# A change to a kernel

A Trainium2 kernel in raw Bass. Each change is traced through the code before it is run; then its result is given, and at the end why.

## The inputs

From the reference program:

~~~python
kernel_name = 'mk_recurrent_d1_jaxref_r8_8d5eb6'
~~~

The reference program's inputs, by name, type and shape:

~~~text
L0_attn_hidden_states: float32 [2, 1024, 512]
L0_attn_W_in: float32 [2048, 512]
L0_attn_conv_w: float32 [1024, 4]
L0_attn_conv_b: float32 [1024]
L0_attn_W_x: float32 [64, 1024]
L0_attn_W_dt: float32 [1024, 32]
L0_attn_b_dt: float32 [1024]
L0_attn_A_log: float32 [1024, 16]
L0_attn_D: float32 [1024]
L0_attn_W_out: float32 [512, 1024]
L0_ffn_gate_w: float32 [512, 8]
L0_ffn_expert_w: float32 [8, 512, 512]
~~~

## The kernel

This version passes the check below. Parts that the changes do not touch are left out, as marked.

~~~python
from contextlib import ExitStack
import concourse.bass as bass
from concourse import mybir
F32 = mybir.dt.float32
I32 = mybir.dt.int32
ALU = mybir.AluOpType
ACT = mybir.ActivationFunctionType
AX_X = mybir.AxisListType.X
P = 128
BATCH, SEQ, H = 2, 1024, 512
D_IN, N, K, R, E = 1024, 16, 4, 32, 8
TOK = BATCH * SEQ
TC = 512
NCH = TOK // TC
PER_ROW = SEQ // TC
NT = D_IN // P
HK = H // P
TT = TC // P
NG = 4
NQ = N // NG
CH = P // NG
NR = P // CH
UNITS = NR * NQ
# ... lines 24 to 28 left out
QUADS = NQ * TILES
RING = 4
REP = 16 * NR
RT = SEQ // P
SLOTS = 2 * RT + E - 1
ROWS = SLOTS * P
# ... lines 35 to 41 stand in the diff
    return SLOT_STEPS.get(NT * (c % PER_ROW) + t, (None, None))
def early_x(c, t):
# ... lines 44 to 48 left out
def on_pool(m):
    return m % NQ in POOL_QUADS.get(m // NQ % (PER_ROW * NT), ())
def dve_pairs(m):
    return m - pool_pairs(m)
def kept_states(m):
    c, rest = divmod(m, NQ * NT)
    kept = 2 * NQ * NT * ((c + 1) // 2)
    return kept + (2 * rest if c % PER_ROW < PER_ROW - 1 else 0)
def scan_moe(nc, x, wx_in, wg_in, wdt_in, wxp, wring, gate_w, means, a_log, conv_w, conv_b, d_skip,
             token_ids, route_consts, bc_dram, rep_rows, xn_rows, xnT_rows, order, slot_rows, s_rows, out):
    with ExitStack() as ctx:
# ... lines 60 to 63 left out
        def sem(name):
            return ctx.enter_context(nc.semaphore(name))
        xnT = sb("xnT", 2, HK, TC)
        w_out = sb("w_out", NT, H)
        drive = sb("drive", RING, NR, TC)
        rep = sb("rep", 2, NR, 2, TC)
# ... lines 70 to 80 left out
        b_all, c_all = sb("b_all", NQ, TC), sb("c_all", NQ, TC)
# ... lines 82 to 93 left out
        a_neg = sb("a_neg", NT * UNITS)
        cw, cb, dsk = sb("cw", NT * K), sb("cb", NT), sb("dsk", NT)
        ident = sb("ident", P)
# ... lines 97 to 104 left out
        ident_i, stats, mv = spare[0][:, 0:P], spare[1][:, 0:96], spare[1][:, 96:128]
        stats, mv = stats.rearrange("p (k f) -> p k f", f=6), mv.rearrange("p (k f) -> p k f", f=2)
        nv, nl, nr, nt_, m1 = (spare[1][:, 128 + 16 * k:144 + 16 * k] for k in range(5))
        logit, rank, cmp_ = (spare[2][:, 128 * k:128 * (k + 1)].rearrange("p (t e) -> p t e", e=E) for k in range(3))
        first, both, pos = (spare[0][:, 128 * k:128 * (k + 1)].rearrange("p (t e) -> p t e", e=E) for k in (1, 2, 3))
# ... lines 110 to 113 left out
        before, ones, slot_no = consts[:, 0:P], consts[:, P:2 * P], consts[:, 2 * P:2 * P + SLOTS]
        r1, r2, e1, e2, e_no = (spare[3][:, lo:lo + n] for lo, n in ((288, 16), (304, 16), (320, 16), (336, 16), (352, BATCH * SLOTS)))
        logit_T, past = res, res[:, 0:BATCH * SLOTS * E].rearrange("p (b j e) -> p b j e", j=SLOTS, e=E)
        x_in = rep[:, :, :, :, :].rearrange("p a r k t -> p (a r k) t")
        x_w = drive[:, 0:2, :, :].rearrange("p s r t -> p (s r) t")
        later_xnT = xy[:, 1, :, :].rearrange("p (c k) t -> p c k t", k=HK)
        second = [x_slot[:, :], xT_slot[:, :, :].rearrange("p k m -> p (k m)"), y_slot[:, :], res[:, :]]
        sc = ps("sc_ps", NR, TC)
        y_ps, x_ps, dt_ps, f_ps = ps("y_ps", TC), ps("x_ps", TC), ps("dt_ps", TC), ps("f_ps", TC)
        def x_bank(j):
            return (x_ps[:, :], sc[:, 2, :], sc[:, 3, :])[j % 3] if j < NT else x_ps[:, :]
        def padded(j):
            if j >= NT or j % 3 == 0:
                return x_pad[:, :]
            return drive[:, 1 + j % 3, 0:2, :].rearrange("p r t -> p (r t)")[:, 0:TC + K - 1]
        def out_bank(c, i):
            if c < NCH - 1:
                return x_ps[:, :] if i % 2 == 0 else f_ps[:, :]
            return (x_ps[:, :], dt_ps[:, :], f_ps[:, :], sc[:, 0, :])[i]
        def gate_bank(c, t):
            return x_ps if t == NT - 1 and c < NCH - 1 else dt_ps
        def residual(c, i):
            return w_ring[:, 1, i, :] if c < NCH - 1 else b_all[:, i, :]
        def xn_part(c, h):
# ... lines 138 to 143 stand in the diff
        s_wdt = sem("s_wdt")
        s_dtu = sem("s_dtu")
        s_wr = [sem(f"s_wr{s}") for s in range(2)]
# ... lines 147 to 153 stand in the diff
        s_res = [sem(f"s_res{c}") for c in range(NCH)]
        s_out = [sem(f"s_out{i}") for i in range(TT)]
        id_zero, id_ok = sem("id_zero"), sem("id_ok")
        stack_ok = sem("stack_ok")
        a_exp, a_ok = sem("a_exp"), sem("a_ok")
        dve_link, act_link = sem("dve_link"), sem("act_link")
# ... lines 160 to 162 left out
        lgT_mm, lgT_ok, lg_mm = sem("lgT_mm"), sem("lgT_ok"), sem("lg_mm")
        lg_d, lg_e = sem("lg_d"), sem("lg_e")
        pick_ok, pos_mm = sem("pick_ok"), sem("pos_mm")
        slot_ok, prob_ok = sem("slot_ok"), sem("prob_ok")
        tok_zero = sem("tok_zero")
        s_zero, s_xn = sem("s_zero"), sem("s_xn")
        s_scat, s_list = [sem(f"s_scat{b}") for b in range(BATCH)], sem("s_list")
# ... lines 170 to 192 left out
        x_t = x.rearrange("(n p) h -> n p h", p=P)
# ... lines 194 to 196 left out
        def column(t, q, r):
            return t * UNITS + q * NR + r
        def low_done(eng, m):
            if on_pool(m):
                eng.wait_ge(pool_ok, pool_pairs(m + 1))
# ... lines 202 to 216 stand in the diff
                             (cw[:, :], conv_w), (cb[:, :], conv_b), (dsk[:, :], d_skip),
                             (mean_w[0:SSM, :], means), (tok_ids[:, :], token_ids),
                             (consts[:, :], route_consts)):
                sp.dma_start(dst, src).then_inc(s_const, 16)
            for g in range(1, NCH):
                for i in range(TT):
                    sp.dma_start(x_in[:, g * TT + i, :], x_t[g * TT + i]).then_inc(s_x[g], 16)
# ... lines 224 to 235 left out
            for b in range(BATCH):
                sp.dma_start(order[b].rearrange("(p j) o -> p (j o)", p=P),
                             slot_tok[:, SLOTS * b:SLOTS * (b + 1)]).then_inc(s_zero, 16)
            for k in range(16):
                sp.wait_ge(xn_ok, k + 1)
                sp.dma_start(xn_rows[P * k:P * (k + 1), :], x_in[:, k, :]).then_inc(s_xn, 16)
# ... lines 242 to 244 left out
            def load_order(b):
                sp.wait_ge(s_scat[b], 16 * 2 * RT)
# ... lines 247 to 249 left out
            def load_expert(b, j):
# ... lines 251 to 254 left out
                row = sp.value_load(e_row[0:1, SLOTS * b + j:SLOTS * b + j + 1], min_val=0, max_val=P * (E - 1))
# ... lines 256 to 260 left out
            def spread(k):
                sp.wait_ge(s_dtu, 16 * (k + 1))
                if k >= 2:
                    sp.wait_ge(decay_ok, UNITS * (k - 1))
                    drives_done(sp, NQ * (k - 1))
# ... lines 266 to 272 stand in the diff
            def spread_rows(c, q, k, dst, done):
                rows = bc_dram[c, k:k + N, :].rearrange("(o g q) t -> q o g t", o=1, q=NQ)[q]
                sp.dma_start(dst[:, q, :], rows.broadcast_to([CH, NG, TC])).then_inc(done[q], 16)
            def spread_b(c, q):
                if q == 0:
                    sp.wait_ge(s_bc0, 16 * (c + 1))
                if c:
                    drives_done(sp, NQ * (NT * c - 1) + q + 1)
                spread_rows(c, q, 0, b_all, s_b)
            def spread_c(c, q):
                if c:
                    m = NQ * (NT * c - 1) + q
# ... lines 285 to 296 left out
            def load_residual(c):
                rows = x[TC * c:TC * (c + 1), :].rearrange("(i p) h -> p i h", p=P)
                if c == NCH - 1:
                    drives_done(sp, QUADS)
                    sp.dma_start(b_all[:, :, :], rows).then_inc(s_res[c], 16)
# ... lines 302 to 304 left out
                sp.dma_start(w_ring[:, 1, :, :], rows).then_inc(s_res[c], 16)
# ... lines 306 to 313 left out
            for n in range(TILES):
# ... lines 315 to 317 left out
                if n == 3:
                    for half in range(2):
                        sp.dma_start(w_out[:, HK * half:HK * (half + 1), :], wring[E + half]).then_inc(s_wo, 16)
# ... lines 321 to 371 left out
        def _(pool):
            pool.memset(ident_i[:, :], 0.0).then_inc(id_zero, 1)
            pool.wait_ge(id_zero, 1)
            pool.affine_select(out=ident[:, :], in_=ident_i[:, :], compare_op=ALU.not_equal, fill=1.0, base=0,
                               pattern=[[-1, P]], channel_multiplier=1).then_inc(id_ok, 1)
            pool.memset(slot_tok[:, :], 0).then_inc(tok_zero, 1)
            def put_in_order(b, lo, hi):
                for k in range(RT * b + lo, RT * b + hi):
                    for row in (row1, row2):
# ... lines 381 to 388 stand in the diff
            def gather_slot(b, j):
                if j is None:
# ... lines 391 to 400 left out
            def gather_pairs(c, lo, hi):
                b = c // PER_ROW
                if lo == 0:
# ... lines 404 to 406 left out
                for i in range(lo, hi):
# ... lines 408 to 413 left out
            def drives(m):
# ... lines 415 to 424 left out
                pool.tensor_tensor(drive[:, m % RING, :, :], rep[:, n % 2, :, 1, :],
                                   b_all[:, q:q + 1, :].broadcast_to([P, NR, TC]), ALU.mult).then_inc(drive_ok, 1)
            def low_products(m):
# ... lines 428 to 431 left out
                pool.wait_ge(scan_ok, NR * m + 2)
# ... lines 433 to 436 left out
                pool.tensor_tensor(drive[:, m % RING, 0:2, :], drive[:, m % RING, 0:2, :],
                                   c_all[:, q:q + 1, :].broadcast_to([P, 2, TC]), ALU.mult).then_inc(pool_ok, 1)
# ... lines 439 to 445 left out
            for n in range(TILES):
# ... lines 447 to 450 left out
                added = c - 1 if (c and even and t == 1) or (not even and t == NT - 1) else None
                drives(NQ * n + 2)
# ... lines 453 to 468 stand in the diff
                put_in_order(*puts_at(n, 2))
                if added is not None:
# ... lines 471 to 473 left out
                drives(NQ * n + 5)
                low_products(NQ * n + 3)
# ... lines 476 to 485 left out
                add_residual(NCH - 1, i)
        @block.scalar
# ... lines 488 to 494 stand in the diff
                ins.then_inc(act_link, 1)
                act.wait_ge(act_link, links[0])
            def copy_transposed(tiles):
                for k in tiles:
                    act.wait_ge(tr_mm, k + 1)
                    c, j = divmod(k, TT)
                    to = xnT[:, c, :, :] if c < 2 else later_xnT[:, c - 2, :, :]
                    act.copy(to[:, :, P * j:P * (j + 1)],
                             sc[:, k % 2, :].rearrange("p (k t) -> p k t", k=HK)).then_inc(tr_ev, 1)
            def copy_x(j):
                c, t = divmod(j, NT)
                kept = j - 2 if j < NT else j
                if kept > 0:
                    act.wait_ge(conv_ok, kept)
                    act.wait_ge(halo_ok, kept)
                pad = halo[:, t, :] if c % PER_ROW else no_halo[:, :]
                act.activation(padded(j)[:, 0:K - 1], pad, ACT.Copy).then_inc(pad_ok, 1)
                act.wait_ge(x_mm, j + 1)
                act.copy(padded(j)[:, K - 1:], x_bank(j)).then_inc(x_ev, 1)
                act.wait_ge(pad_ok, j + 1)
                act.wait_ge(x_ev, j + 1)
                act.activation(x_bank(j), padded(j)[:, 0:TC], ACT.Identity, scale=cw[:, t * K:t * K + 1],
                               bias=cb[:, t:t + 1]).then_inc(tap_ok, 1)
                act.activation(halo[:, t, :], padded(j)[:, TC:TC + K - 1], ACT.Copy).then_inc(halo_ok, 1)
            def silu_x(j):
                c, t = divmod(j, NT)
                act.wait_ge(conv_ok, j + 1)
                act.activation(xy[:, c % 2, t, :], xy[:, c % 2, t, :], ACT.Silu).then_inc(x_ok, 1)
            act.wait_ge(ln_v, 1)
            link(act.activation(nl[:, 0:TT], nv[:, 0:TT], ACT.Ln))
            act.activation(nr[:, 0:TT], nl[:, 0:TT], ACT.Exp, scale=-0.5).then_inc(ln_r, 1)
            act.wait_ge(s_const, 16 * 9)
            act.activation(a_neg[:, :], a_neg[:, :], ACT.Exp).then_inc(a_exp, 1)
            copy_transposed(range(TT))
            copy_x(0)
            copy_x(1)
            act.wait_ge(ln_v, 2)
            link(act.activation(nl[:, TT:], nv[:, TT:], ACT.Ln))
            act.activation(nr[:, TT:], nl[:, TT:], ACT.Exp, scale=-0.5).then_inc(ln_r, 1)
            act.preload_act_table_set(SILU)
# ... lines 535 to 544 stand in the diff
                if k:
                    act.wait_ge(dt_ok, k)
                act.activation(t_e[:, :], dt_ps[:, :], ACT.Abs).then_inc(abs_ok, 1)
                act.wait_ge(abs_ok, k + 1)
                act.activation(t_e[:, :], t_e[:, :], ACT.Exp, scale=-1.0).then_inc(exp_ok, 1)
# ... lines 550 to 552 left out
            def keep_dt(k):
# ... lines 554 to 556 left out
                act.copy(dt, dt_ps[:, :]).then_inc(dt_cp, 1)
            def keep_states(m, h):
                n, q = divmod(m, NQ)
# ... lines 560 to 562 left out
                lo = column(t, q, 2 * h)
                if h == 0 and on_pool(m):
                    last = drive[:, m % RING, 0:2, TC - 1]
                else:
                    last = sc[:, 2 * h:2 * h + 2, TC - 1]
                act.activation(state[:, lo:lo + 2], last, ACT.Copy).then_inc(state_ok, 1)
            def decays(m, h):
                n, q = divmod(m, NQ)
                if n >= TILES:
                    return
                t = n % NT
                if m:
                    if h:
                        act.wait_ge(high_ok, m)
                    elif on_pool(m - 1):
                        act.wait_ge(scan_ok, NR * (m - 1) + 2)
                    else:
                        act.wait_ge(low_ok, dve_pairs(m))
# ... lines 581 to 588 stand in the diff
                                   scale=a_neg[:, lo:lo + 1]).then_inc(decay_ok, 1)
            def copy_slot_T(b, j):
# ... lines 591 to 598 left out
                act.copy(xT_slot[:, :, :], f_ps[:, :].rearrange("p (k t) -> p k t", k=HK)).then_inc(xt_ev, 1)
            def copy_slot_y(b, j):
# ... lines 601 to 608 left out
                act.copy(y_slot[:, :], f_ps[:, :]).then_inc(f_ev, 1)
# ... lines 610 to 615 left out
            def copy_out(c, i):
# ... lines 617 to 619 left out
                act.copy(moe[:, i, :], x_ps[:, :]).then_inc(s_ev, 1)
# ... lines 621 to 630 left out
            def diagonal(n):
                if n:
                    act.wait_ge(skip_mm, n)
                act.activation(diag[:, :], ident[:, :], ACT.Copy, scale=dsk[:, n % NT:n % NT + 1]).then_inc(diag_ok, 1)
# ... lines 635 to 647 left out
            def silu_moe(c, lo, hi):
                act.wait_ge(comb_ok, TT * c + hi)
                act.activation(moe[:, lo:hi, :], moe[:, lo:hi, :], ACT.Silu).then_inc(moe_ok, hi - lo)
# ... lines 651 to 655 left out
            def rms_root(c):
                act.wait_ge(mean_mm, c + 1)
                link(act.activation(t_w[0:SSM, :], x_ps[0:SSM, :], ACT.Ln, bias=eps[0:SSM, 0:1]))
                act.activation(t_w[0:SSM, :], t_w[0:SSM, :], ACT.Exp, scale=-0.5).then_inc(ssm_r, 1)
# ... lines 660 to 673 stand in the diff
                b, even = c // PER_ROW, c % PER_ROW == 0
                first_slot, second_slot = slots_at(c, t)
                left_slot = slots_at((n - 1) // NT, (n - 1) % NT)[1] if n else None
# ... lines 677 to 683 stand in the diff
                    keep_dt(n + 1)
                copy_slot_y(b, left_slot)
# ... lines 686 to 693 left out
                decays(m + 1, 0)
                if early is not None:
                    copy_x(NT * (c + 1) + early)
                decays(m + 1, 1)
# ... lines 698 to 702 left out
                decays(m + 2, 0)
# ... lines 704 to 730 left out
                elif n + 2 < TILES:
                    softplus(n + 2)
                decays(m + 4, 0)
# ... lines 734 to 738 left out
        def _(dve):
            links = [0]
            def link(ins):
                links[0] += 1
                ins.then_inc(dve_link, 1)
                dve.wait_ge(dve_link, links[0])
            def newton(v, r, t):
                link(dve.tensor_tensor(t, v, r, ALU.mult))
                link(dve.tensor_tensor(t, t, r, ALU.mult))
                link(dve.tensor_scalar(t, t, -0.5, 1.5, ALU.mult, ALU.add))
                link(dve.tensor_tensor(r, r, t, ALU.mult))
            dve.memset(dt_in[:, :], 1.0).then_inc(dve_link, 1)
# ... lines 751 to 764 stand in the diff
                dve.wait_ge(dve_link, links[0])
                dve.tensor_scalar(nv[:, lo:hi], mv[:, lo:hi, 1], LN_EPS, None, ALU.add).then_inc(ln_v, 1)
            def normalise(tiles):
                for k in tiles:
                    dve.tensor_scalar(x_in[:, k, :], x_in[:, k, :], mv[:, k, 0:1], nr[:, k:k + 1],
                                      ALU.subtract, ALU.mult).then_inc(xn_ok, 1)
# ... lines 771 to 777 stand in the diff
            link(dve.tensor_reduce(stack[:, :], ident[:, :].rearrange("p (c g) -> p c g", g=NG), AX_X, ALU.add))
# ... lines 779 to 785 stand in the diff
                    dve.wait_ge(lg_mm, 1)
                    link(dve.tensor_copy(logit[:, :, :].rearrange(per_chunk, j=TT),
                                         sc[:, 3, :].rearrange("p (j c f) -> p c j f", c=NCH, f=CH)[:, :, :, 0:E]))
                    link(dve.tensor_reduce(m1, logit[:, :, :], AX_X, ALU.max))
                    link(dve.memset(rank[:, :, :], 0.0))
                for e in range(lo, hi):
                    if e:
                        dve.tensor_tensor(cmp_[:, :, 0:e], logit[:, :, e:e + 1].broadcast_to([P, 16, e]),
                                          logit[:, :, 0:e], ALU.is_gt).then_inc(dve_link, 1)
                        links[0] += 1
                    dve.tensor_tensor(cmp_[:, :, e:E], logit[:, :, e:e + 1].broadcast_to([P, 16, E - e]),
                                      logit[:, :, e:E], ALU.is_ge).then_inc(dve_link, 1)
                    links[0] += 1
                    dve.wait_ge(dve_link, links[0])
                    link(dve.tensor_tensor(rank[:, :, :], rank[:, :, :], cmp_[:, :, :], ALU.add))
                if hi < E:
                    return
                link(dve.tensor_tensor(logit[:, :, :], logit[:, :, :],
                                       m1.rearrange("p (t o) -> p t o", o=1).broadcast_to([P, 16, E]),
                                       ALU.subtract))
                dve.sem_inc(lg_d, 1)
                link(dve.tensor_scalar(first[:, :, :], rank[:, :, :], 1.0, None, ALU.is_le))
                link(dve.tensor_scalar(both[:, :, :], rank[:, :, :], 2.0, None, ALU.is_le))
# ... lines 809 to 816 stand in the diff
                    link(dve.tensor_tensor(ah[:, :, j, :], ah[:, :, j - 1, :], in_tile[:, :, j - 1, :], ALU.add))
                link(dve.tensor_tensor(count[:, :, :], ah[:, :, RT - 1, :], in_tile[:, :, RT - 1, :], ALU.add))
                link(dve.tensor_scalar(tiles[:, :, :], count[:, :, :], 0.0, None, ALU.is_gt))
                for j in range(1, RT):
# ... lines 821 to 823 left out
                for e in range(1, E):
                    link(dve.tensor_tensor(tile0[:, :, e], tile0[:, :, e - 1], tiles[:, :, e - 1], ALU.add))
                link(dve.tensor_tensor(tile1[:, :, :], tile0[:, :, :], tiles[:, :, :], ALU.add))
                link(dve.tensor_tensor(pos[:, :, :], ahead[:, :, :], earlier, ALU.add))
                for b in range(BATCH):
                    link(dve.scalar_tensor_tensor(out=pos[:, RT * b:RT * (b + 1), :],
                                                  in0=tile0[:, b:b + 1, :].broadcast_to([P, RT, E]), scalar=float(P),
                                                  in1=pos[:, RT * b:RT * (b + 1), :], op0=ALU.mult, op1=ALU.add))
                link(dve.tensor_tensor(both[:, :, :], both[:, :, :], first[:, :, :], ALU.subtract))
                for pick, r, row in ((first, r1, row1), (both, r2, row2)):
                    link(dve.tensor_tensor(sel[:, :, :], pick[:, :, :], pos[:, :, :], ALU.mult))
                    link(dve.tensor_reduce(r, sel[:, :, :], AX_X, ALU.add))
                    link(dve.tensor_copy(row[:, :], r))
                for b in range(BATCH):
                    link(dve.tensor_tensor(past[:, b, :, :], tile1[:, b:b + 1, :].broadcast_to([P, SLOTS, E]),
# ... lines 839 to 843 left out
                dve.sem_inc(slot_ok, 1)
            def route_weights():
                dve.wait_ge(lg_e, 1)
                for pick, e_sum in ((first, e1), (both, e2)):
                    link(dve.tensor_tensor(sel[:, :, :], pick[:, :, :], logit[:, :, :], ALU.mult))
                    link(dve.tensor_reduce(e_sum, sel[:, :, :], AX_X, ALU.add))
                link(dve.tensor_tensor(r1, e1, e2, ALU.add))
                link(dve.reciprocal(r1, r1))
                link(dve.tensor_tensor(p1[:, :], e1, r1, ALU.mult))
                dve.tensor_tensor(p2[:, :], e2, r1, ALU.mult).then_inc(prob_ok, 1)
            def convolve(j):
                c, t = divmod(j, NT)
                dve.wait_ge(tap_ok, j + 1)
                if c == 1:
                    dve.wait_ge(s_stage, 16 * (NCH - 2))
                    dve.wait_ge(lgT_mm, 1)
                if c >= 2:
                    dve.wait_ge(o_mm, TT * (c - 1))
                for k in range(1, K):
                    tap = dve.scalar_tensor_tensor(out=x_bank(j) if k < K - 1 else xy[:, c % 2, t, :], in0=padded(j)[:, k:k + TC],
                                                   scalar=cw[:, t * K + k:t * K + k + 1], in1=x_bank(j),
                                                   op0=ALU.mult, op1=ALU.add)
                    if k < K - 1:
# ... lines 867 to 880 stand in the diff
                dve.wait_ge(ln_ok, k + 1)
                link(dve.scalar_tensor_tensor(out=dt_ps[:, :], in0=dt_ps[:, :], scalar=0.0, in1=t_e[:, :],
                                              op0=ALU.max, op1=ALU.add))
                link(dve.scalar_tensor_tensor(out=dt_ps[:, :], in0=t_w[:, :], scalar=-1.0, in1=dt_ps[:, :],
                                              op0=ALU.add, op1=ALU.subtract))
                dve.tensor_tensor(dt_ps[:, :], t_l[:, :], dt_ps[:, :], ALU.subtract).then_inc(sp_ok, 1)
                dve.wait_ge(sp_ok, k + 1)
                dve.wait_ge(x_ok, k + 1)
                if k:
                    dve.wait_ge(s_dtu, 16 * k)
                dve.tensor_tensor(u, dt_ps[:, :], xy[:, c % 2, t, :], ALU.mult).then_inc(dt_ok, 1)
# ... lines 892 to 898 stand in the diff
                    dve.wait_ge(state_ok, kept_states(m - NQ * NT) + h + 1)
                for r in (2 * h, 2 * h + 1):
                    lo = column(t, q, r)
                    to = drive[:, m % RING, r, :] if h == 0 and on_pool(m) else sc[:, r, :]
                    dve.wait_ge(decay_ok, NR * m + r + 1)
                    dve.tensor_tensor_scan(to, sc[:, r, :], drive[:, m % RING, r, :],
                                           state[:, lo:lo + 1] if follows else 0.0,
                                           ALU.mult, ALU.add).then_inc(scan_ok, 1)
            def products(m, h):
                n, q = divmod(m, NQ)
                c, t = divmod(n, NT)
                dve.wait_ge(scan_ok, NR * m + 2 * h + 2)
                if t == 0:
                    dve.wait_ge(s_c[q], 16 * (c + 1))
                dve.tensor_tensor(drive[:, m % RING, 2 * h:2 * h + 2, :], sc[:, 2 * h:2 * h + 2, :],
                                  c_all[:, q:q + 1, :].broadcast_to([P, 2, TC]),
                                  ALU.mult).then_inc(high_ok if h else low_ok, 1)
            def low(m):
                scans(m, 0)
                if not on_pool(m):
                    products(m, 0)
            def high(m):
                scans(m, 1)
                products(m, 1)
            def gate_tile(n):
                c, t = divmod(n, NT)
                dve.wait_ge(sum_ok, NQ * (n + 1))
                dve.wait_ge(g_ok, n + 1)
                dve.tensor_tensor(xy[:, c % 2, t, :], y_ps[:, :], gate[:, :], ALU.mult).then_inc(gated, 1)
            def combine(c):
                for i in range(TT):
                    k = TT * c + i
                    dve.wait_ge(scaled, k + 1)
                    dve.scalar_tensor_tensor(out=moe[:, i, :], in0=second[i], scalar=p2[:, k:k + 1], in1=moe[:, i, :],
                                             op0=ALU.mult, op1=ALU.add).then_inc(comb_ok, 1)
            def out_tile(c, i):
# ... lines 935 to 940 left out
                dve.tensor_tensor(moe[:, i, :], s_part, moe[:, i, :], ALU.mult).then_inc(o_mul, 1)
            def rms(c):
                dve.wait_ge(ssm_r, c + 1)
                r, mean, tmp = t_w[0:SSM, :], x_ps[0:SSM, :], t_l[0:SSM, :]
                link(dve.scalar_tensor_tensor(out=mean, in0=mean, scalar=RMS_EPS, in1=r, op0=ALU.add, op1=ALU.mult))
                link(dve.tensor_tensor(mean, mean, r, ALU.mult))
                link(dve.scalar_tensor_tensor(out=tmp, in0=mean, scalar=-3.0, in1=r, op0=ALU.add, op1=ALU.mult))
                if c:
                    dve.wait_ge(s_bc0, 16 * c)
# ... lines 950 to 966 stand in the diff
                early, late = early_x(c, t), late_x(c, t)
                chunk_end = t == NT - 1 and c < NCH - 1
# ... lines 969 to 978 stand in the diff
                    step_sizes(n + 1)
                low(m + 1)
                if early is not None:
                    convolve(NT * (c + 1) + early)
                if after_odd and t == 2:
                    out_tile(c - 1, 3)
                high(m + 1)
                low(m + 2)
                if after_odd and t == 1:
                    out_tile(c - 1, 0)
                high(m + 2)
                if late is not None:
                    convolve(NT * (c + 1) + late)
# ... lines 992 to 996 left out
                low(m + 3)
# ... lines 998 to 1014 left out
        def _(pe):
            pe.wait_ge(id_ok, 1)
            def transposes(tiles):
                for k in tiles:
                    pe.wait_ge(xn_ok, k + 1)
                    if k >= 2:
                        pe.wait_ge(tr_ev, k - 1)
                    for h in range(HK):
                        last = pe.transpose(sc[:, k % 2, P * h:P * (h + 1)], x_in[:, k, P * h:P * (h + 1)],
                                            ident[:, :])
                    last.then_inc(tr_mm, 1)
            def router_logits():
                for h in range(HK):
                    for c in range(NCH):
                        last = pe.matmul(f_ps[CH * c:CH * (c + 1), :], w_gate[:, h, :],
                                         xn_part(c, h), start=(h == 0), stop=(h == HK - 1))
                last.then_inc(lgT_mm, 1)
            def turn_logits():
                pe.wait_ge(lgT_ok, 1)
                for j in range(TT):
                    last = pe.transpose(sc[:, 3, P * j:P * (j + 1)], logit_T[:, P * j:P * (j + 1)], ident[:, :])
                last.then_inc(lg_mm, 1)
# ... lines 1037 to 1043 stand in the diff
                c, t = divmod(j, NT)
                for h in range(HK):
                    last = pe.matmul(x_bank(j), w(h), xnT[:, c % 2, h, :],
                                     start=(h == 0), stop=(h == HK - 1))
                last.then_inc(x_mm, 1)
            def next_x(j):
# ... lines 1050 to 1052 left out
                if t == 0:
# ... lines 1054 to 1058 left out
                    elif c >= 2:
                        pe.wait_ge(o_mul, TT * (c - 1))
                project_x(j, lambda h: w_x[:, h, :])
            def add_ssm(c, t):
                pe.wait_ge(x_ok, NT * c + t + 1)
                mm = pe.matmul(dt_ps[0:SSM, :], w_ssm[:, t, :], xy[:, c % 2, t, :], start=(t == 0), stop=(t == NT - 1))
                if t == NT - 1:
                    mm.then_inc(ssm_mm, 1)
            def means_of(c):
                pe.wait_ge(sq_ok, c + 1)
                pe.wait_ge(x_ok, NT * (c + 1))
                pe.matmul(x_ps[0:SSM, :], mean_w[0:SSM, :], t_e[0:SSM, :], start=True, stop=True).then_inc(mean_mm, 1)
            def step_sizes(k):
                c, t = divmod(k, NT)
                if t == 0:
                    pe.wait_ge(dtin_ok, c + 1)
                if k:
                    pe.wait_ge(dt_ok, k)
                    pe.wait_ge(dt_cp, k)
                if k >= 2:
                    pe.wait_ge(g_ok, k - 1)
                pe.wait_ge(s_wdt, 16)
                pe.matmul(dt_ps[:, :], w_dt[:, t, :], dt_in[:, :], start=True, stop=True).then_inc(dt_mm, 1)
# ... lines 1082 to 1095 left out
            def turn_slot(b, j):
# ... lines 1097 to 1104 left out
                for h in range(HK):
                    last = pe.transpose(f_ps[:, P * h:P * (h + 1)], x_slot[:, P * h:P * (h + 1)], ident[:, :])
                last.then_inc(xt_mm, 1)
            def expert(b, j):
# ... lines 1109 to 1114 left out
                for h in range(HK):
                    last = pe.matmul(f_ps[:, :], xT_slot[:, h, :], w_ring[:, j % 2, h, :],
                                     start=(h == 0), stop=(h == HK - 1))
                last.then_inc(f_mm, 1)
            def skip(n):
# ... lines 1120 to 1123 left out
                pe.matmul(y_ps[:, :], diag[:, :], xy[:, c % 2, t, :], start=True, stop=False).then_inc(skip_mm, 1)
            def sums(m):
                low_done(pe, m)
                pe.wait_ge(high_ok, m + 1)
                for r in range(NR):
                    last = pe.matmul(y_ps[CH * r:CH * (r + 1), :], stack[:, :], drive[:, m % RING, r, :],
                                     start=False, stop=(m % NQ == NQ - 1))
                last.then_inc(sum_ok, 1)
            def out_tile(c, i, lo=0, hi=NT):
# ... lines 1133 to 1135 left out
                pe.wait_ge(gated, NT * c + hi)
# ... lines 1137 to 1148 left out
                elif lo == 0:
                    if i == 0:
                        pe.wait_ge(s_ev, TT * (b + 1))
                    elif i == 1:
                        pe.wait_ge(g_ok, TILES)
                    elif i == 2:
# ... lines 1155 to 1158 left out
                for t in range(lo, hi):
                    last = pe.matmul(bank, xy[:, c % 2, t, P * i:P * (i + 1)], w_out[:, t, :],
                                     start=(t == 0), stop=(t == NT - 1))
                if hi == NT:
                    last.then_inc(o_mm, 1)
            transposes(range(TT))
            pe.wait_ge(s_const, 16 * 9)
            pe.wait_ge(s_xw, 16)
            pe.wait_ge(tr_ev, TT)
            for t in range(NT):
                if t >= 3:
# ... lines 1170 to 1187 stand in the diff
                m = NQ * n
                b, even = c // PER_ROW, c % PER_ROW == 0
# ... lines 1190 to 1193 left out
                if chunk_end:
                    step_sizes(n + 1)
# ... lines 1196 to 1253 left out
    for lo, count in ((0, R), (R, N), (R + N, N)):
# ... lines 1255 to 1293 left out
~~~

## The check

Each version is built for the chip and then run in the instruction-level simulator with its race detector on. The run must end, and the outputs must be finite and agree with the reference within bounds. A version can fail by a data race, a semaphore race, a deadlock, NaN or inf, wrong values, a read of memory that it has not written, or a refusal by the build. The simulator fills memory that was never written with NaN and refuses most reads of bytes that still belong to an earlier tile.

## Change 1, to the kernel above

~~~diff
--- before.py
+++ after.py
@@ -35,7 +35,6 @@
 POOL_QUADS = {k: (0, 1, 2) if 1 < k < 14 else () for k in range(16)}
 SLOT_STEPS = {2: (None, 0), 3: (1, 2), 4: (3, 4), 5: (5, 6), 6: (7, 8), 7: (9, 10),
               8: (11, 12), 9: (13, 14), 10: (15, 16), 11: (17, 18), 12: (19, 20), 13: (21, 22)}
-TURNS = {2: range(4, 6), 3: range(6, 8), 4: range(8, 10), 5: range(10, 12), 6: range(12, 14), 7: range(14, 16)}
 EARLY_X = {3: 1, 4: 3, 5: 5, 6: 7}
 LATE_X = {2: 0, 3: 2, 4: 4, 5: 6}
 def slots_at(c, t):
@@ -138,6 +137,7 @@
             return xnT[:, c, h, :] if c < 2 else later_xnT[:, c - 2, h, :]
         first_ok = sem("first_ok")
         s_const = sem("s_const")
+        s_x0 = [sem(f"s_x0_{i}") for i in range(TT)]
         s_x = [sem(f"s_x{g}") for g in range(NCH)]
         s_xw = sem("s_xw")
         s_wx, s_wg = sem("s_wx"), sem("s_wg")
@@ -147,7 +147,7 @@
         s_bc0 = sem("s_bc0")
         s_b = [sem(f"s_b{q}") for q in range(NQ)]
         s_c = [sem(f"s_c{q}") for q in range(NQ)]
-        s_rep = [sem(f"s_rep{a}") for a in range(2)]
+        s_rep = [[sem(f"s_rep{a}_{h}") for h in range(2)] for a in range(2)]
         s_wo = sem("s_wo")
         s_stage, s_xnT = sem("s_stage"), sem("s_xnT")
         s_ev, s_keep, s_s = sem("s_ev"), sem("s_keep"), sem("s_s")
@@ -202,15 +202,16 @@
             else:
                 eng.wait_ge(low_ok, dve_pairs(m + 1))
         def drives_done(eng, count):
-            eng.wait_ge(first_ok, 1)
+            eng.wait_ge(first_ok, 2)
             if count > 1:
                 eng.wait_ge(drive_ok, count - 1)
         def rep_landed(eng, k):
-            eng.wait_ge(s_rep[k % 2], REP * (k // 2 + 1))
+            for h in range(2):
+                eng.wait_ge(s_rep[k % 2][h], REP // 2 * (k // 2 + 1))
         @block.sync
         def _(sp):
             for i in range(TT // 2):
-                sp.dma_start(x_in[:, i, :], x_t[i]).then_inc(s_x[0], 16)
+                sp.dma_start(x_in[:, i, :], x_t[i]).then_inc(s_x0[i], 16)
             sp.dma_start(x_w[:, :, :].rearrange("p t (k m) -> p t k m", k=HK),
                          wx_in.rearrange("t p k m -> p t k m")).then_inc(s_xw, 16)
             for dst, src in ((a_neg[:, :], a_log), (w_ssm[:, :, :], wxp), (w_gate[:, :, :], gate_w),
@@ -266,7 +267,7 @@
                 for r in range(NR):
                     rows = rep_rows[k % 2, CH * r:CH * (r + 1), :].rearrange("c (o f) -> c o f", o=1)
                     sp.dma_start(rep[:, k % 2, r, :, :].rearrange("p k t -> p (k t)"),
-                                 rows.broadcast_to([CH, NG, 2 * TC])).then_inc(s_rep[k % 2], 16)
+                                 rows.broadcast_to([CH, NG, 2 * TC])).then_inc(s_rep[k % 2][r // 2], 16)
             def store_rows(c):
                 sp.wait_ge(dtin_ok, c + 1)
                 sp.dma_start(bc_dram[c], dt_in[R:R + 2 * N, :]).then_inc(s_bc0, 16)
@@ -381,8 +382,10 @@
                         pool.indirect_dma_start(order[b][:, :], bass.IndirectOffsetOnAxis(ap=row[:, k:k + 1], axis=0),
                                                 tok_ids[:, k:k + 1], None).then_inc(s_scat[b], 16)
             def puts_at(n, q):
-                if n < 2:
-                    return 0, NQ * n + q, NQ * n + q + 1
+                if n == 0:
+                    return 0, (0, 0, 1, 3)[q], (0, 1, 3, 4)[q]
+                if n == 1:
+                    return 0, NQ + q, NQ + q + 1
                 if n < 6 and q in (0, 2):
                     return 1, 2 * (n - 2) + q // 2, 2 * (n - 2) + q // 2 + 1
                 return 0, 0, 0
@@ -453,16 +456,16 @@
                 low_products(NQ * n)
                 if after_odd or after_even:
                     gather_pairs(c - 1, 0, 2)
-                if n == 0:
-                    pool.wait_ge(slot_ok, 1)
-                    pool.wait_ge(s_const, 16 * 9)
-                    pool.wait_ge(s_zero, 16 * BATCH)
                 put_in_order(*puts_at(n, 0))
                 gather_slot(b, second_slot)
                 drives(NQ * n + 3)
                 low_products(NQ * n + 1)
                 if after_odd or after_even:
                     gather_pairs(c - 1, 2, TT)
+                if n == 0:
+                    pool.wait_ge(slot_ok, 1)
+                    pool.wait_ge(s_const, 16 * 9)
+                    pool.wait_ge(s_zero, 16 * BATCH)
                 put_in_order(*puts_at(n, 1))
                 drives(NQ * n + 4)
                 low_products(NQ * n + 2)
@@ -488,7 +491,7 @@
         def _(act):
             links = [0]
             for i in range(TT // 2, TT):
-                act.dma_start(x_in[:, i, :], x_t[i]).then_inc(s_x[0], 16)
+                act.dma_start(x_in[:, i, :], x_t[i]).then_inc(s_x0[i], 16)
             act.preload_act_table_set(LNEXP)
             def link(ins):
                 links[0] += 1
@@ -535,10 +538,10 @@
             silu_x(0)
             for t in range(2, NT):
                 copy_x(t)
-                copy_transposed(TURNS[t])
+                if t == NT - 1:
+                    copy_transposed(range(TT, 6))
                 silu_x(t - 1)
-            act.wait_ge(lgT_mm, 1)
-            act.copy(logit_T[:, :], f_ps[:, :]).then_inc(lgT_ok, 1)
+            copy_transposed(range(6, 10))
             silu_x(NT - 1)
             def softplus(k):
                 act.wait_ge(dt_mm, k + 1)
@@ -581,8 +584,8 @@
                     keep_states(m - 1, h)
                     if (m - 1) // (NQ * NT) % PER_ROW < PER_ROW - 1:
                         act.wait_ge(state_ok, kept_states(m - 1) + h + 1)
-                if q == 0 and h == 0:
-                    rep_landed(act, n)
+                if q == 0:
+                    act.wait_ge(s_rep[n % 2][h], REP // 2 * (n // 2 + 1))
                 for r in (2 * h, 2 * h + 1):
                     lo = column(t, q, r)
                     act.activation(sc[:, r, :], rep[:, n % 2, r, 0, :], ACT.Exp,
@@ -660,14 +663,18 @@
             rms(0)
             act.preload_act_table_set(LNEXP)
             rms_root(0)
+            copy_transposed(range(10, 16))
             softplus(0)
             keep_dt(0)
+            act.wait_ge(lgT_mm, 1)
+            act.copy(logit_T[:, :], f_ps[:, :]).then_inc(lgT_ok, 1)
             keep_rows(0)
-            act.wait_ge(lg_d, 1)
-            act.activation(logit[:, :, :], logit[:, :, :], ACT.Exp).then_inc(lg_e, 1)
             softplus(1)
             act.wait_ge(a_ok, 1)
             decays(0, 0)
+            decays(0, 1)
+            act.wait_ge(lg_d, 1)
+            act.activation(logit[:, :, :], logit[:, :, :], ACT.Exp).then_inc(lg_e, 1)
             for n in range(TILES):
                 c, t = divmod(n, NT)
                 m = NQ * n
@@ -677,7 +684,8 @@
                 early, late, left = early_x(c, t), late_x(c, t), late_x(c, t - 1)
                 chunk_end = t == NT - 1 and c < NCH - 1
                 rms_tile = t == NT - 2 and c < NCH - 1
-                decays(m, 1)
+                if n:
+                    decays(m, 1)
                 if chunk_end:
                     softplus(n + 1)
                 elif t < NT - 1:
@@ -751,14 +759,16 @@
             dve.memset(no_halo[:, :], 0.0).then_inc(dve_link, 1)
             dve.memset(eps[:, :], RMS_EPS).then_inc(dve_link, 1)
             links[0] += 3
-            def variances(chunks):
-                for g in chunks:
+            def spreads(g):
+                if g:
                     dve.wait_ge(s_x[g], 16 * TT)
-                    for k in range(g * TT, (g + 1) * TT):
-                        dve.bn_stats(stats[:, k, :], x_in[:, k, :]).then_inc(dve_link, 1)
-                        links[0] += 1
+                for k in range(g * TT, (g + 1) * TT):
+                    if g == 0:
+                        dve.wait_ge(s_x0[k], 16)
+                    dve.bn_stats(stats[:, k, :], x_in[:, k, :]).then_inc(dve_link, 1)
+                    links[0] += 1
+            def variances(lo, hi):
                 dve.wait_ge(dve_link, links[0])
-                lo, hi = chunks[0] * TT, (chunks[-1] + 1) * TT
                 for k in range(lo, hi):
                     dve.bn_aggr(mv[:, k, :], stats[:, k, :]).then_inc(dve_link, 1)
                     links[0] += 1
@@ -771,7 +781,8 @@
             def roots(count, lo, hi):
                 dve.wait_ge(ln_r, count)
                 newton(nv[:, lo:hi], nr[:, lo:hi], nt_[:, lo:hi])
-            variances([0])
+            spreads(0)
+            variances(0, TT)
             roots(1, 0, TT)
             normalise(range(TT))
             dve.wait_ge(id_ok, 1)
@@ -779,7 +790,6 @@
             dve.sem_inc(stack_ok, 1)
             dve.wait_ge(a_exp, 1)
             dve.tensor_scalar(a_neg[:, :], a_neg[:, :], -1.0, None, ALU.mult).then_inc(a_ok, 1)
-            variances(list(range(1, NCH)))
             per_chunk, per_row = "p (c j) e -> p c j e", "p (b j) e -> p b j e"
             def route_ranks(lo, hi):
                 if lo == 0:
@@ -809,8 +819,8 @@
                 dve.sem_inc(pick_ok, 1)
             def route_rows():
                 dve.wait_ge(pos_mm, 1)
-                earlier = y_ps[:, 0:128].rearrange("p (t e) -> p t e", e=E)
-                in_tile = y_ps[:, 128:256].rearrange("p (b j e) -> p b j e", j=RT, e=E)
+                earlier = f_ps[:, 0:128].rearrange("p (t e) -> p t e", e=E)
+                in_tile = f_ps[:, 128:256].rearrange("p (b j e) -> p b j e", j=RT, e=E)
                 ah = ahead[:, :, :].rearrange(per_row, j=RT)
                 link(dve.memset(ahead[:, :, :], 0.0))
                 for j in range(1, RT):
@@ -867,14 +877,21 @@
                         link(tap)
                     else:
                         tap.then_inc(conv_ok, 1)
+            spreads(1)
+            spreads(2)
+            convolve(0)
+            spreads(3)
+            variances(TT, NCH * TT)
+            convolve(1)
+            roots(2, TT, NCH * TT)
             dve.wait_ge(dve_link, links[0])
-            convolve(0)
-            roots(2, TT, NCH * TT)
-            normalise(TURNS[2])
-            convolve(1)
-            for t in range(2, NT):
-                if t + 1 in TURNS:
-                    normalise(TURNS[t + 1])
+            convolve(2)
+            normalise(range(TT, 2 * TT))
+            convolve(3)
+            normalise(range(2 * TT, 3 * TT))
+            convolve(4)
+            normalise(range(3 * TT, 4 * TT))
+            for t in range(5, NT):
                 convolve(t)
             def step_sizes(k):
                 c, t = divmod(k, NT)
@@ -892,7 +909,9 @@
             def scans(m, h):
                 n, q = divmod(m, NQ)
                 c, t = divmod(n, NT)
-                if h == 0:
+                if m == 0:
+                    dve.wait_ge(first_ok, h + 1)
+                elif h == 0:
                     drives_done(dve, m + 1)
                 follows = c % PER_ROW > 0
                 if follows:
@@ -950,17 +969,20 @@
                     dve.wait_ge(dt_mm, NT * c)
                 dve.scalar_tensor_tensor(out=dt_in[0:SSM, :], in0=tmp, scalar=-0.5, in1=dt_ps[0:SSM, :],
                                          op0=ALU.mult, op1=ALU.mult).then_inc(dtin_ok, 1)
-            route_ranks(0, E // 2)
             rms(0)
-            route_ranks(E // 2, E)
             step_sizes(0)
-            route_rows()
-            route_weights()
-            rep_landed(dve, 0)
+            route_ranks(0, E)
             dve.wait_ge(s_b[0], 16)
             dve.wait_ge(conv_ok, NT)
-            dve.tensor_tensor(drive[:, 0, :, :], rep[:, 0, :, 1, :],
-                              b_all[:, 0:1, :].broadcast_to([P, NR, TC]), ALU.mult).then_inc(first_ok, 1)
+            for h in range(2):
+                dve.wait_ge(s_rep[0][h], REP // 2)
+                dve.tensor_tensor(drive[:, 0, 2 * h:2 * h + 2, :], rep[:, 0, 2 * h:2 * h + 2, 1, :],
+                                  b_all[:, 0:1, :].broadcast_to([P, 2, TC]), ALU.mult).then_inc(first_ok, 1)
+                scans(0, h)
+                products(0, h)
+                if h == 0:
+                    route_rows()
+            route_weights()
             for n in range(TILES):
                 c, t = divmod(n, NT)
                 m = NQ * n
@@ -969,10 +991,11 @@
                 rms_tile = t == NT - 2 and c < NCH - 1
                 even = c % PER_ROW == 0
                 after_odd, after_even = c and even, not even
-                low(m)
-                if n == 0:
+                if n:
+                    low(m)
+                    high(m)
+                else:
                     step_sizes(1)
-                high(m)
                 if n:
                     gate_tile(n - 1)
                 if chunk_end:
@@ -1037,7 +1060,7 @@
             def count_pairs():
                 pe.wait_ge(pick_ok, 1)
                 for k, m in enumerate((before, ones)):
-                    last = pe.matmul(y_ps[:, P * k:P * (k + 1)], m, both[:, :, :].rearrange("p t e -> p (t e)"),
+                    last = pe.matmul(f_ps[:, P * k:P * (k + 1)], m, both[:, :, :].rearrange("p t e -> p (t e)"),
                                      start=True, stop=True)
                 last.then_inc(pos_mm, 1)
             def project_x(j, w):
@@ -1170,18 +1193,18 @@
                     pe.wait_ge(conv_ok, t - 2)
                 project_x(t, lambda h: x_w[:, t, P * h:P * (h + 1)])
                 if t >= 2:
-                    transposes(TURNS[t])
                     add_ssm(0, t - 2)
             add_ssm(0, NT - 2)
+            transposes(range(TT, 10))
+            add_ssm(0, NT - 1)
+            means_of(0)
+            transposes(range(10, 16))
+            step_sizes(0)
             pe.wait_ge(tr_ev, NCH * TT)
             router_logits()
-            add_ssm(0, NT - 1)
             turn_logits()
-            means_of(0)
-            step_sizes(0)
+            step_sizes(1)
             count_pairs()
-            step_sizes(1)
-            pe.wait_ge(slot_ok, 1)
             pe.wait_ge(stack_ok, 1)
             for n in range(TILES):
                 c, t = divmod(n, NT)
~~~

### Trace

1. The hunks, in the diff's order.
- `TURNS` is removed. The turns (PE transposes of normalised x tiles, copied to xnT or later_xnT by ScalarE) get fixed ranges instead.
- `s_x0[i]`: one semaphore for each of the first four x tiles, in place of `s_x[0]`.
- `s_rep` is split per half: `s_rep[a][h]`, two DMAs each.
- `drives_done` waits `first_ok` 2. `rep_landed` waits both halves.
- SP and ACT loads of x increment `s_x0[i]`. `spread` increments `s_rep[k % 2][r // 2]`.
- Pool: `puts_at` for n = 0 changes. The waits on `slot_ok`, `s_const`, `s_zero` move later.
- ACT prologue: `copy_transposed(range(TT, 6))` at t = 7, then `range(6, 10)`. The logit_T copy moves out.
- ACT `decays` waits one half of rep.
- ACT before the main loop: turns 10 to 15, the logit_T copy, both halves of decays(0), then the `lg_d` wait.
- DVE: `variances` is split into `spreads` and `variances`. Normalisation is interleaved with convolve 0 to 4.
- DVE routing: counts are read from `f_ps` instead of `y_ps`. The first quad is done in halves, with route_rows between them.
- PE: counts go to `f_ps`. Transposes move after `add_ssm(0, NT - 2)`. The `slot_ok` wait goes.

2. First x tiles. SP issues i = 0, 1 and ACT issues i = 2, 3, each adding 16 to its own `s_x0[i]`. DVE waits `dve.wait_ge(s_x0[k], 16)` before `bn_stats` of tile k. Each semaphore has one DMA, so 16 means all landed. For g = 1, 2, 3, `s_x[g]` gets 4 * 16 = 64 and the wait is 16 * TT = 64. `s_x[0]` is neither incremented nor waited in the printed code. This hunk is sound.

3. Rep halves. REP = 16 * NR = 64 with NR = 4. r = 0, 1 give 32 to half 0 and r = 2, 3 give 32 to half 1; the waits use REP // 2 * (k // 2 + 1) = 32 for k = 0 and 1, 64 for k = 2. In `decays`, h = 0 reads r = 0, 1 and waits half 0; h = 1 reads r = 2, 3 and waits half 1. Counts and halves agree.

4. Pool order for n = 0. `puts_at(0, q)` gives ranges (0,0), (0,1), (1,3), (3,4), so all four columns are covered once. The q = 0 call is empty and comes before the moved `slot_ok` wait; q = 1 comes after it. No row index is read early.

5. The prologue handshake between PE and ACT, by hand. Both are in-order queues as far as their waits go.
PE: `transposes(range(TT))` gives tr_mm = 4. The loop over t = 0..7 projects x and, for t >= 2, runs `add_ssm(0, t - 2)`; at t = 7 this is add_ssm(0, 5), which needs x_ok >= 6. After the loop comes the context line `add_ssm(0, NT - 2)` = add_ssm(0, 6), with `pe.wait_ge(x_ok, NT * c + t + 1)`, which is x_ok >= 7. Only after that does PE reach the added `transposes(range(TT, 10))`.

6. ACT on the same stretch. `silu_x(0)`, then t = 2 gives silu_x(1), and so on up to t = 6, silu_x(5). That makes x_ok = 6. At t = 7: `copy_x(t)` first, then
`if t == NT - 1: copy_transposed(range(TT, 6))`,
then `silu_x(t - 1)` = silu_x(6), the seventh increment of x_ok.
`copy_transposed` with k = 4 opens with `act.wait_ge(tr_mm, k + 1)`, which is tr_mm >= 5.

7. Can anything supply tr_mm = 5 before x_ok = 7? `tr_mm` is incremented only by `last.then_inc(tr_mm, 1)` inside `transposes`. The calls are `range(TT)`, then `range(TT, 10)` after add_ssm(0, 6), then `range(10, 16)`. The in-loop `transposes(TURNS[t])` is removed by the diff, so tr_mm stays at 4. `x_ok` is incremented only by `silu_x`, which ACT runs in order. The cycle is: PE at x_ok >= 7 needs ACT's silu_x(6), ACT stands at tr_mm >= 5 before it, and that needs PE past add_ssm(0, 6).
In the version before, turns 14 and 15 were issued by PE inside the t = 7 iteration, before add_ssm(0, 6), so ACT's copies could proceed. The move breaks precisely that.

8. Could the earlier part stop first? DVE: spreads(1), spreads(2), convolve(0), spreads(3), variances, convolve(1), roots(2). `roots` waits ln_r 2, which ACT gives after copy_x(0), copy_x(1) and ln_v 2; copy_x(1) needs only x_mm 2, as kept = -1. DVE then runs convolve(2), normalise of 4 to 7, and so on. ACT's copy_x(3) waits conv_ok 1 and copy_x(7) waits conv_ok 5, all available from convolve(0) to (4). PE's projections at t >= 3 wait conv_ok t - 2. All of these progress, so both engines do arrive at the two waits in step 7.

9. The remaining places, briefly. Counts in `f_ps`: PE writes them after lgT_ok (through turn_logits) and pick_ok, so logit_T has been copied out. The later expert use of `f_ps` depends on gathers behind `slot_ok`, though some waits there are left out.
`decays(0, 1)` now writes `sc[:, 3, :]` on ACT before `act.wait_ge(lg_d, 1)`, while DVE's route_ranks copies logits out of `sc[:, 3, :]` after lg_mm. Does anything order the read first? Printed waits on ACT are dt_mm 2, dt_ok 1, a_ok, `s_rep[0][0]` and `s_rep[0][1]`, among others, and none follows that DVE read; lines 262 to 265 of `spread` are left out. This is a possible second fault, later than step 7 and reached only if the prologue gets through.

10. Weighing. The cycle in steps 5 to 7 has no timing in it: whatever the DMA delays, ACT waits for tr_mm 5 and PE for x_ok 7. The possible PSUM conflict on `sc` bank 3 lies behind it. The forecast is that the run stops in the prologue with PE and ACT waiting on each other, and DVE then starved of tap_ok or ssm results.

Verdict before the run: it deadlocks (chance of passing: 2 in 100).

### Result

The version deadlocked.

~~~text
DeadlockException: Deadlock detected!
simulate(): machine quiescent with 28 timeline(s) still parked — deadlock:
  core 0 I-115: parked on SemWait { wait: SyncWait { sync_type: semaphore, id: 155, ant_name: Some("tr_ev"), wait_mode: sem_ge_imm, wait_value: Some(12), wait_reg: None }, receive_overhead_ns: 0 }
  core 0 I-1330: parked on SemWait { wait: SyncWait { sync_type: semaphore, id: 126, ant_name: Some("s_rep0_0"), wait_mode: sem_ge_imm, wait_value: Some(32), wait_reg: None }, receive_overhead_ns: 8 }
  core 0 I-2400: parked on SemWait { wait: SyncWait { sync_type: semaphore, id: 154, ant_name: Some("tr_mm"), wait_mode: sem_ge_imm, wait_value: Some(5), wait_reg: None }, receive_overhead_ns: 8 }
[cut]
~~~

## Trying a fix

Step 7 found it: the printed `tr_mm` 5 is ACT's `copy_transposed(range(TT, 6))`. `tr_ev` 12 and `s_rep0_0` 32 likely starve behind it; the rest is cut. PE must transpose before `add_ssm(0, NT - 2)`. Step 9's unordered `sc` bank 3 needs `lg_d` before `decays(0, 1)`.

~~~diff
--- before.py
+++ after.py
@@ -673,6 +673,6 @@
             act.wait_ge(a_ok, 1)
             decays(0, 0)
+            act.wait_ge(lg_d, 1)
             decays(0, 1)
-            act.wait_ge(lg_d, 1)
             act.activation(logit[:, :, :], logit[:, :, :], ACT.Exp).then_inc(lg_e, 1)
             for n in range(TILES):
@@ -1195,6 +1195,6 @@
                 if t >= 2:
                     add_ssm(0, t - 2)
+            transposes(range(TT, 10))
             add_ssm(0, NT - 2)
-            transposes(range(TT, 10))
             add_ssm(0, NT - 1)
             means_of(0)
~~~

Transposes 4 and 5 need only `xn_ok` and `tr_ev` 4, so ACT reaches `silu_x(6)`; its copies 6 to 9 then feed the later transposes. `lg_d` follows DVE's read of bank 3 and comes before DVE's first wait on `s_rep` or `decay_ok`, so the moved wait closes no cycle. The remaining risk is an SP or Pool wait in left-out lines, or a routing scratch alias that the later order exposes. Chance of passing: 77 in 100.

The patched version passed the check.

The run confirms that the patched version gets past the prologue; it was not run on a chip. Swapping the two PE lines cures the deadlock. It gives up `add_ssm(0, NT - 2)` ahead of turns 6 to 9, though only 4 and 5 had to move. The `lg_d` hunk holds `decays(0, 1)` until the ranks are done; no run tested it alone, so its fault is not proven. `tr_ev` 12 does starve behind `tr_mm` 5: only `copy_transposed` raises `tr_ev`, and it stops at 4. That `s_rep0_0` 32 starves there too rests on the left-out code that raises `s_dtu`.

## Why change 1 failed

The deciding rule is that a queue blocked at a wait issues nothing behind it. Before the change, TensorE ran turns 14 and 15 inside the t = 7 iteration, ahead of the wait for the seventh `silu_x`. After it, turns 4 and 5 stand behind that wait on TensorE, while ScalarE waits for turn 4 before it runs that `silu_x`. The Trainium skill's hang guide (Debugging Trainium Hangs) lists an unsatisfiable set of semaphore waits as a cause of hangs, so a chip would hang too; not run.

The trace in hindsight. The forecast of a deadlock was right, by the real cause. Step 7 decided it, with the counts of steps 5 and 6.

Step 10 names two ends for DVE, and the first, "starved of tap_ok", does not hold. copy_x(7) comes before the stuck turn, so `tap_ok` can reach 8 and DVE can stop at `ssm_r` in rms(0).

Step 9's second fault is not settled by the runs. `dt_mm` 2 orders TensorE's write of `sc[:, 3, :]` but not DVE's read, and `dt_ok` 1 precedes that read. The patched version puts the wait on `lg_d` between that read and `decays(0, 1)`, so its pass does not show whether the fault was real. Step 9 is also false where it says that lines 262 to 265 of `spread` are left out: they are printed, and for k = 0 they hold only the wait on `s_dtu` 16. What is left out is the code that raises `s_dtu`, and some waits for the expert's `f_ps`.

To carry over. When two engines hand work back and forth and one side's block moves past a wait, write both queues' order side by side and count each semaphore at the wait that the block moved past and at the other queue's first wait for what the moved block raises.
